# A change to a kernel

A Trainium2 kernel in raw Bass. Each change is traced through the code before it is run; then its result is given, and at the end why.

## The inputs

From the reference program:

~~~python
kernel_name = 'mk_seq_preln_d1_jaxref_r4_0e1c33'
~~~

The reference program's inputs, by name, type and shape:

~~~text
L0_attn_x: float32 [4, 2048, 256]
L0_attn_Wq: float32 [256, 256]
L0_attn_Wm: float32 [256, 256]
L0_attn_W1: float32 [256, 512]
L0_attn_W2: float32 [512, 256]
L0_attn_g1: float32 [256]
L0_attn_b1: float32 [256]
L0_attn_g2: float32 [256]
L0_attn_b2: float32 [256]
L0_ffn_sim_matrix: float32 [256, 8]
L0_ffn_gates: float32 [8]
L0_ffn_q_proj: float32 [8, 256, 128]
L0_ffn_k_proj: float32 [8, 256, 128]
L0_ffn_v_proj: float32 [8, 256, 128]
L0_ffn_o_proj: float32 [8, 128, 256]
~~~

## The kernel

This version passes the check below. Parts that the changes do not touch are left out, as marked.

~~~python
from contextlib import ExitStack
import concourse.bass as bass
from concourse import mybir
ALU = mybir.AluOpType
ACT = mybir.ActivationFunctionType
F32 = mybir.dt.float32
F32R = mybir.dt.float32r
AX_X = mybir.AxisListType.X
P = 128
TILES = 4
BLOCK = P * TILES
LN_EPS = 1e-5
# ... lines 13 to 24 left out
def value(n):
    return n.register * n.mul + n.off if isinstance(n, Affine) else n
class Blk:
# ... lines 28 to 36 left out
    def turn(self):
        return self.b * (self.per_batch // 2) + self.j // 2
    def plus(self, k):
        j = self.j + k
        b = self.b + j // self.per_batch if not 0 <= j < self.per_batch else self.b
        if isinstance(b, int) and b >= self.batches:
            return None
        return Blk(b, j % self.per_batch, self.batches, self.per_batch)
class Flag:
    def __init__(self, sem, per, ahead=0):
        self.sem, self.per, self.ahead = sem, per, ahead
    def at(self, n, k=None):
        return value((n + self.ahead) * self.per + (self.per if k is None else k))
    def grant(self, eng):
        eng.sem_inc(self.sem, self.ahead * self.per)
def settle(eng, paces):
    eng.sem_inc(paces[eng.engine])
def loop_blocks(eng, batches, per_batch, body):
    with eng.Fori(0, batches - 1, 1) as b:
        for j in range(per_batch):
            own = Affine(eng.snap(b + (j + 1)), 1, -(j + 1))
            body(Blk(own, j, batches, per_batch))
    for j in range(per_batch):
        body(Blk(batches - 1, j, batches, per_batch))
# ... lines 61 to 63 left out
    def sb(self, name, shape, dt=F32):
        return self.stack.enter_context(self.nc.sbuf_tensor(self.prefix + name, shape, dt))
# ... lines 66 to 69 left out
    def flag(self, name, per, ahead=0):
        return Flag(self.sem(name), per, ahead)
def rows(dram, blk, width):
    return dram[bass.ds(value(blk.s * BLOCK), BLOCK), :].rearrange("(t p) c -> p t c", p=P)
def product(eng, out, pairs, begin=True, end=True):
    n = 3 * len(pairs)
    i = 0
    for (ah, al), (bh, bl) in pairs:
        for a, b in ((ah, bl), (ah, bh), (al, bh)):
            last = eng.matmul(out, a, b, start=(begin and i == 0), stop=(end and i == n - 1))
            i += 1
    return last
def stage1(nc, t, d):
    B, NB, C = d["B"], d["NB"], d["C"]
    H = 8
    with ExitStack() as st:
# ... lines 86 to 95 left out
        negmur = c.sb("negmur", [P, 2, TILES])
        hT_hi = c.sb("hT_hi", [P, 2, BLOCK], F32R)
# ... lines 98 to 104 stand in the diff
        wq_hi = c.sb("wq_hi", [P, 2, C], F32R)
        wq_lo = c.sb("wq_lo", [P, 2, C], F32R)
        wm = c.sb("wm", [P, 2, C])
        w1 = c.sb("w1", [P, 2, 2 * C])
# ... lines 109 to 113 left out
        gT = c.sb("gT", [P, 2, C])
# ... lines 115 to 117 left out
        gw_st_hi = c.sb("gw_st_hi", [P, 2, 2 * C], F32R)
        gw_st_lo = c.sb("gw_st_lo", [P, 2, 2 * C], F32R)
# ... lines 120 to 125 left out
        qp = [c.ps(f"qp{i}", [P, 2, C]) for i in range(2)]
        kvp = [c.ps(f"kvp{i}", [P, 2, C]) for i in range(2)]
        misc = [c.ps(f"misc{i}", [P, 2 * C]) for i in range(2)]
# ... lines 129 to 131 left out
        x_in = [c.flag(f"x_in{i}", 16) for i in range(2)]
# ... lines 133 to 143 left out
        h_ready = c.flag("h_ready", TILES)
        base_ready = c.flag("base_ready", TILES)
        base_out = [c.flag(f"base_out{i}", 16) for i in range(2)]
        transposed = c.flag("transposed", 2)
        hi_ready = c.flag("hi_ready", 2)
        lo_ready = c.flag("lo_ready", 2)
        q_done = c.flag("q_done", 2)
        neg_ready = c.flag("neg_ready", 2)
        q_copied = c.flag("q_copied", 2)
        exp_ready = c.flag("exp_ready", 2)
# ... lines 154 to 160 stand in the diff
        g_done = c.flag("g_done", 1)
        gT_done = c.flag("gT_done", 1)
        gT_copied = c.flag("gT_copied", 1)
        gw_done = c.flag("gw_done", 2)
        fold_hi = c.flag("fold_hi", 3)
        fold_lo = c.flag("fold_lo", 3, ahead=1)
        fold_out = c.flag("fold_out", 16 * 5, ahead=1)
        x2d, feat2d, base2d = t["x2d"], t["feat"], t["base"]
        paces = {e.engine: c.sem(f"pace_{k}") for k, e in enumerate((nc.sync, nc.gpsimd, nc.vector))}
        with nc.Block() as block:
            @block.sync
            def _(sp):
# ... lines 173 to 177 left out
                for k in (0, 1):
                    blk = first.plus(k)
                    sp.dma_start(x[:, blk.par, :, :], rows(x2d, blk, C)).then_inc(x_in[blk.par].sem, 16)
# ... lines 181 to 183 left out
                sp.dma_start(w1[:, :, :], t["W1"].rearrange("(h p) n -> p h n", p=P)).then_inc(small_in, 16)
                sp.dma_start(w2_raw[:, :, :], t["W2"].rearrange("(h p) n -> p h n", p=P)).then_inc(small_in, 16)
                E, D = d["E"], d["D"]
                for k, name in enumerate(("Wqe", "Wke", "Wve")):
                    for half in range(2):
                        dst = w_raw[:, half * E * 3 * D:(half + 1) * E * 3 * D].rearrange("p (e n) -> p e n", e=E)
                        sp.dma_start(dst[:, :, k * D:(k + 1) * D],
# ... lines 191 to 209 stand in the diff
                        sp.wait_ge(fold_hi.sem, fold_hi.at(blk.b))
                        settle(sp, paces)
                        sp.wait_ge(fold_lo.sem, fold_lo.at(blk.b))
                        settle(sp, paces)
# ... lines 214 to 217 left out
                        sp.dma_start(t["gw_hi"][r, :], gw_st_hi[:, :, :].bitcast(F32).rearrange("p h n -> p (h n)")).then_inc(fold_out.sem, 16)
                        sp.dma_start(t["gw_lo"][r, :], gw_st_lo[:, :, :].bitcast(F32).rearrange("p h n -> p (h n)")).then_inc(fold_out.sem, 16)
                loop_blocks(sp, B, NB, body)
                turns = B * NB // 2
                for par in range(2):
                    sp.wait_ge(base_out[par].sem, base_out[par].at(turns - 1))
                    sp.wait_ge(feat_out[par].sem, feat_out[par].at(turns - 1))
                sp.wait_ge(fold_out.sem, fold_out.at(B - 1))
                settle(sp, paces)
            @block.gpsimd
            def _(pool):
                summed.grant(pool)
# ... lines 230 to 238 left out
                for k in range(4):
                    pool.wait_ge(consts, 7 + k)
# ... lines 241 to 246 stand in the diff
                    pool.tensor_scalar(negmu[:, p, :], mv[:, p, :, 0], -1.0, None, ALU.mult).then_inc(pool_small.sem, 1)
                    pool.wait_ge(pool_small.sem, pool_small.at(blk.s, 1))
                    pool.tensor_tensor(rstd[:, p, :], ve[:, p, :], t["minus_half"][:, 0:TILES], ALU.pow).then_inc(pool_small.sem, 1)
                    pool.wait_ge(pool_small.sem, pool_small.at(blk.s, 3))
                    settle(pool, paces)
                    pool.tensor_scalar(rstd1[:, p, :], rstd[:, p, :], 1.0, None, ALU.add).then_inc(pool_small.sem, 1)
# ... lines 253 to 260 stand in the diff
                pool.tensor_scalar(simn[:, 0, :], simn[:, 1, :], NORM_EPS, None, ALU.max).then_inc(gate_pool, 1)
                pool.wait_ge(gate_pool, 2)
                pool.tensor_tensor(simn[:, 2, :], simn[:, 0, :], t["minus_one"][:, 0:8], ALU.pow).then_inc(gate_pool, 1)
                pool.wait_ge(gate_act, 1)
                pool.tensor_scalar(gates[:, 0, :], gates[:, 1, :], 1.0, None, ALU.add).then_inc(gate_pool, 1)
                pool.wait_ge(gate_pool, 4)
                pool.tensor_tensor(t["sig"][:, :], gates[:, 0, :], t["minus_one"][:, 0:8], ALU.pow).then_inc(gate_pool, 1)
# ... lines 268 to 278 stand in the diff
                        cols = bass.ds(value(blk.s * n), n)
                        pool.tensor_copy(hi[:, cols], raw[:, cols]).then_inc(w_split.sem, 1)
                        parts.append((raw[:, cols], hi[:, cols], lo[:, cols]))
# ... lines 282 to 295 stand in the diff
                fold_lo.grant(dve)
# ... lines 297 to 300 left out
                def moments(blk):
                    p = blk.par
                    dve.wait_ge(x_in[p].sem, x_in[p].at(blk.turn))
                    for i in range(TILES):
                        dve.bn_stats(stats[:, p, i, :], x[:, p, i, :]).then_inc(st_ready.sem, 1)
                    dve.wait_ge(st_ready.sem, st_ready.at(blk.s))
                    settle(dve, paces)
                    for i in range(TILES):
                        dve.bn_aggr(mv[:, p, i, :], stats[:, p, i, :]).then_inc(mv_ready.sem, 1)
# ... lines 310 to 315 stand in the diff
                def split_low(blk):
                    for half in range(2):
# ... lines 318 to 331 stand in the diff
                moments(first.plus(1))
                normalise(first)
                normalise(first.plus(1))
# ... lines 335 to 339 left out
                dve.tensor_copy(simn[:, 0, :], misc[0][:, 0:8]).then_inc(gate_dve, 1)
# ... lines 341 to 348 left out
                split_low(first)
# ... lines 350 to 378 stand in the diff
            def _(act):
                def split_high(blk):
# ... lines 381 to 393 stand in the diff
                def residual(blk):
# ... lines 395 to 400 stand in the diff
                act.wait_ge(small_in, 16 * 5)
# ... lines 402 to 418 stand in the diff
                        act.activation(ks_st[:, :], misc[0][:, 0:C], ACT.Copy).then_inc(ks_copied.sem, 1)
                        act.wait_ge(g_done.sem, g_done.at(blk.b))
# ... lines 421 to 441 stand in the diff
                        cols = slice(i * P, (i + 1) * P)
                        last = product(pe, qp[i // 2][:, i % 2, :],
                                       [((hT_hi[:, hf, cols], hT_lo[:, hf, cols]), (wq_hi[:, hf, :], wq_lo[:, hf, :]))
                                        for hf in range(2)])
                        if i % 2:
                            last.then_inc(q_done.sem, 1)
# ... lines 448 to 450 left out
                for half in range(2):
                    last = pe.matmul(misc[0][:, 0:8], ones[:, :], simsq[:, half, :], start=(half == 0), stop=(half == 1))
# ... lines 453 to 479 stand in the diff
                    pe.wait_ge(kv_masked.sem, kv_masked.at(blk.b))
                    for half in range(2):
                        last = pe.matmul(misc[1][:, half * C:(half + 1) * C], kvT[:, half, :], wm[:, half, :], start=True, stop=True)
                    last.then_inc(g_done.sem, 1)
                    for nh in range(2):
                        for half in range(2):
# ... lines 486 to 497 stand in the diff
    W3 = 3 * D
    CH = TILES * E
    with ExitStack() as st:
        c = Ctx(nc, st, "b_")
        feat = c.sb("feat", [P, 2, TILES, C])
# ... lines 503 to 537 left out
        before = c.sb("before", [P, E, E])
# ... lines 539 to 554 left out
        F = [c.ps(f"F{i}", [P, BLOCK]) for i in range(4)]
# ... lines 556 to 607 left out
        first = Blk(0, 0, B, NB)
# ... lines 609 to 613 left out
        paces = {e.engine: c.sem(f"pace_{k}") for k, e in enumerate((nc.sync, nc.gpsimd, nc.vector))}
        with nc.Block() as block:
            @block.sync
            def _(sp):
                for g in (*x1_out, *route_out, *v_out, *qk_out):
                    g.grant(sp)
                def load_feat(blk):
                    sp.dma_start(feat[:, blk.par, :, :], rows(t["feat"], blk, C)).then_inc(feat_in[blk.par].sem, 16)
                def load_base(blk):
                    sp.dma_start(base[:, blk.par, :, :], rows(t["base"], blk, C)).then_inc(base_in[blk.par].sem, 16)
# ... lines 624 to 635 left out
                load_feat(first.plus(1))
                load_base(first.plus(1))
                for dst, name in ((g1b, "g1"), (g2b, "g2"), (b1b, "b1"), (b2b, "b2")):
                    sp.dma_start(dst[:, :], t[name].partition_broadcast(P)).then_inc(setup_in, 16)
                def body(blk):
                    nxt, after = blk.plus(1), blk.plus(2)
                    if after is not None:
                        sp.wait_ge(fz_ready.sem, fz_ready.at(blk.s))
                        settle(sp, paces)
                        load_feat(after)
                        sp.wait_ge(res_ready.sem, res_ready.at(blk.s))
                        settle(sp, paces)
                        load_base(after)
                    if blk.j == NB - 2 and after is not None:
                        sp.wait_ge(prod_ready.sem, prod_ready.at(nxt.s))
                        settle(sp, paces)
                        load_ksum(after.b)
                        sp.wait_ge(hid_done.sem, hid_done.at(nxt.s))
                        settle(sp, paces)
                        load_fold(after.b)
                    sp.wait_ge(v_lo_ready.sem, v_lo_ready.at(blk.s))
                    settle(sp, paces)
                    sp.dma_start(rows(t["v_hi"], blk, D), v_hi[:, blk.par, :, :].bitcast(F32)).then_inc(v_out[blk.par].sem, 16)
                    sp.dma_start(rows(t["v_lo"], blk, D), v_lo[:, blk.par, :, :].bitcast(F32)).then_inc(v_out[blk.par].sem, 16)
                    cols = bass.ds(value(blk.s * BLOCK), BLOCK)
                    for name, src, ready in (("T_hi", qk_hi, qk_hi_ready), ("T_lo", qk_lo, qk_lo_ready)):
                        sp.wait_ge(ready.sem, ready.at(blk.s))
                        settle(sp, paces)
                        for i, w in enumerate("qk"):
                            sp.dma_start(t[w + name][:, cols], src[:, blk.par, i, :].bitcast(F32)).then_inc(qk_out[blk.par].sem, 16)
                    if nxt is not None:
                        store_front(nxt)
                def store_front(blk):
                    sp.wait_ge(x1_steps.sem, x1_steps.at(blk.s))
                    settle(sp, paces)
                    sp.dma_start(rows(t["x1"], blk, C), x1[:, blk.par, :, :]).then_inc(x1_out[blk.par].sem, 16)
                    sp.wait_ge(route_ready.sem, route_ready.at(blk.s))
                    settle(sp, paces)
                    sp.dma_start(rows(t["route"], blk, E), route[:, blk.par, :, :]).then_inc(route_out[blk.par].sem, 16)
                store_front(first)
                loop_blocks(sp, B, NB, body)
                for par in range(2):
                    for g in (x1_out, route_out, v_out, qk_out):
                        sp.wait_ge(g[par].sem, g[par].at(turns - 1))
                        settle(sp, paces)
            @block.gpsimd
            def _(pool):
                v_lo_ready.grant(pool)
                route_ready.grant(pool)
                pool.memset(before[:, :, :], 1.0).then_inc(setup, 1)
                pool.wait_ge(setup, 1)
                pool.affine_select(out=before[:, :, :], in_=before[:, :, :], compare_op=ALU.is_gt, fill=0.0, base=0,
                                   pattern=[[1, E], [-1, E]], channel_multiplier=0).then_inc(setup, 1)
                pool.wait_ge(setup, 2)
                pool.tensor_scalar(notbefore[:, :, :], before[:, :, :], -1.0, 1.0, ALU.mult, ALU.add).then_inc(setup, 1)
                pool.wait_ge(setup_in, 64)
                pool.tensor_tensor(b12[:, :], b1b[:, :], b2b[:, :], ALU.add).then_inc(setup, 1)
                pool.wait_ge(setup, 4)
                def ksum_product(blk):
                    pool.wait_ge(feat_in[blk.par].sem, feat_in[blk.par].at(blk.turn))
# ... lines 696 to 700 left out
                def normalise_feat(blk):
                    pool.wait_ge(den_ready.sem, den_ready.at(blk.s))
                    settle(pool, paces)
                    pool.tensor_scalar(den[:, 1, :], den[:, 0, :], ATTN_EPS, None, ALU.add).then_inc(z_steps.sem, 1)
# ... lines 705 to 710 left out
                def residual(blk):
                    pool.wait_ge(base_in[blk.par].sem, base_in[blk.par].at(blk.turn))
                    pool.wait_ge(x1_out[blk.par].sem, x1_out[blk.par].at(blk.turn - 1))
                    pool.tensor_tensor(x1[:, blk.par, :, :], base[:, blk.par, :, :],
                                       b12[:, :].unsqueeze(1).to_broadcast([P, TILES, C]), ALU.add).then_inc(res_ready.sem, 1)
                def rstds(blk, n):
                    pool.wait_ge(mv_ready.sem, mv_ready.at(blk.s, (n + 1) * TILES))
                    settle(pool, paces)
                    pool.tensor_scalar(ve[:, n, :], mv[:, n, :, 1], LN_EPS, None, ALU.add).then_inc(rstd_steps.sem, 1)
# ... lines 720 to 729 left out
                    pool.tensor_tensor(nrm[:, 1, :], nrm[:, 0, :], t["half"][:, 0:TILES], ALU.pow).then_inc(rn_steps.sem, 1)
# ... lines 731 to 737 left out
                def routing(blk):
# ... lines 739 to 743 left out
                    pool.tensor_tensor(halves[:, :, 0:4], expo[:, 1, :, 0:4], expo[:, 1, :, 4:8], ALU.add).then_inc(route_steps.sem, 1)
                    pool.wait_ge(route_steps.sem, route_steps.at(blk.s, 2))
                    pool.tensor_tensor(halves[:, :, 4:6], halves[:, :, 0:2], halves[:, :, 2:4], ALU.add).then_inc(route_steps.sem, 1)
                    pool.wait_ge(route_steps.sem, route_steps.at(blk.s, 3))
                    pool.tensor_tensor(total[:, 0, :], halves[:, :, 4], halves[:, :, 5], ALU.add).then_inc(route_steps.sem, 1)
# ... lines 749 to 751 left out
                    pool.wait_ge(route_out[p].sem, route_out[p].at(blk.turn - 1))
                    pool.tensor_tensor(route[:, p, :, :], expo[:, 1, :, :],
                                       total[:, 1, :].unsqueeze(2).to_broadcast([P, TILES, E]), ALU.mult).then_inc(route_ready.sem, 1)
                def v_low(blk, i):
                    p = blk.par
                    if i == 0:
                        pool.wait_ge(v_out[p].sem, v_out[p].at(blk.turn - 1))
# ... lines 759 to 770 left out
                def body(blk):
                    nxt, after = blk.plus(1), blk.plus(2)
# ... lines 773 to 789 left out
            def _(act):
                def f_high(blk):
                    for half in range(2):
                        act.wait_ge(f_transposed.sem, f_transposed.at(blk.s, half + 1))
                        act.activation(fT_hi[:, half, :], F[half][:, :], ACT.Copy).then_inc(f_hi.sem, 1)
# ... lines 795 to 803 left out
                def h2_high(blk):
                    for half in range(2):
                        act.wait_ge(h2_transposed.sem, h2_transposed.at(blk.s, half + 1))
                        act.activation(h2T_hi[:, blk.par, half, :], F[2 + half][:, :], ACT.Copy).then_inc(h2_hi.sem, 1)
# ... lines 808 to 827 left out
                def body(blk):
                    nxt, after = blk.plus(1), blk.plus(2)
                    if nxt is not None:
                        for k in range(4):
                            hidden_high(nxt, k)
                        normalise_x1(nxt)
                    v_high(blk, 0)
                    v_high(blk, 1)
                    if nxt is not None:
                        h2_high(nxt)
                        gate_exp(nxt)
                    v_high(blk, 2)
                    v_high(blk, 3)
                    if after is not None:
                        f_high(after)
                    qk_high(blk)
                loop_blocks(act, B, NB, body)
            @block.vector
            def _(dve):
# ... lines 847 to 858 left out
                def moments(blk, n, i):
                    if n == 0:
                        dve.wait_ge(msg_done.sem, msg_done.at(blk.s, i // 2 + 1))
                    elif n == 1:
                        dve.wait_ge(mlp_done.sem, mlp_done.at(blk.s, i // 2 + 1))
                    else:
                        dve.wait_ge(x1_steps.sem, x1_steps.at(blk.s, TILES + i + 1))
                    src = (msg[i], mlp[i], x1[:, blk.par, i, :])[n]
                    dve.bn_stats(stats[:, n, i, :], src).then_inc(st_ready.sem, 1)
# ... lines 868 to 1005 left out
                def body(blk):
                    nxt, after = blk.plus(1), blk.plus(2)
                    for k in range(CH):
                        if nxt is not None:
                            front(nxt, k)
                        if k == 20 and after is not None:
                            denominators(after)
                        combine(blk, k)
                    if after is not None:
                        f_low(after, 0)
                        f_low(after, 1)
                    dve.wait_ge(qk_out[blk.par].sem, qk_out[blk.par].at(blk.turn - 1))
                    qk_low(blk)
                loop_blocks(dve, B, NB, body)
            @block.tensor
            def _(pe):
# ... lines 1022 to 1025 left out
                def f_transpose(blk):
# ... lines 1027 to 1029 left out
                    for half in range(2):
                        for i in range(TILES):
                            last = pe.transpose(F[half][:, i * P:(i + 1) * P], fz[:, i, half * P:(half + 1) * P], ident[:, :])
                        last.then_inc(f_transposed.sem, 1)
                def message(blk):
                    pe.wait_ge(f_lo.sem, f_lo.at(blk.s))
                    pe.wait_ge(fold_in.sem, fold_in.at(blk.b))
                    for i in range(TILES):
                        cols = slice(i * P, (i + 1) * P)
                        last = product(pe, F[2 + i // 2][:, (i % 2) * C:(i % 2 + 1) * C],
# ... lines 1040 to 1048 left out
                def mlp(blk, bank):
                    pe.wait_ge(h_lo.sem, h_lo.at(blk.s))
                    for i in (2 * bank, 2 * bank + 1):
                        cols = slice(i * P, (i + 1) * P)
                        last = product(pe, F[bank][:, (i % 2) * C:(i % 2 + 1) * C],
                                       [(split(hid_hi, hid_lo, k, cols), split(t["w2_hi"], t["w2_lo"], k)) for k in range(4)])
                    last.then_inc(mlp_done.sem, 1)
                def h2_transpose(blk):
                    for half in range(2):
                        for i in range(TILES):
                            pe.wait_ge(h2_ready.sem, h2_ready.at(blk.s, i + 1))
                            last = pe.transpose(F[2 + half][:, i * P:(i + 1) * P], h2[:, i, half * P:(half + 1) * P], ident[:, :])
                        last.then_inc(h2_transposed.sem, 1)
                def gate(blk):
                    pe.wait_ge(h2_lo.sem, h2_lo.at(blk.s))
                    for i in range(TILES):
                        cols = slice(i * P, (i + 1) * P)
                        last = product(pe, F[i // 2][:, (i % 2) * C:(i % 2 + 1) * C],
# ... lines 1067 to 1078 left out
                def qk_transpose(blk):
                    for i in range(TILES):
                        pe.wait_ge(combined.sem, combined.at(blk.s, last_of_tile(i) + 1))
                        for k in range(2):
                            last = pe.transpose(F[2 + k][:, i * P:(i + 1) * P], acc[:, i, k * D:(k + 1) * D], ident[:, :])
# ... lines 1084 to 1102 left out
                def body(blk):
                    nxt, after = blk.plus(1), blk.plus(2)
                    for k in range(CH):
                        if nxt is not None:
                            front(nxt, k)
                        expert(blk, k)
                    if after is not None:
                        f_transpose(after)
                    qk_transpose(blk)
                loop_blocks(pe, B, NB, body)
class Tally:
    def __init__(self, sem, counts, ahead=0):
        self.sem, self.counts, self.ahead = sem, counts, ahead
    def at(self, blk, k=None):
        within = sum(self.counts[:blk.j]) + (self.counts[blk.j] if k is None else k)
        return value((blk.b + self.ahead) * sum(self.counts) + within)
    def grant(self, eng):
        eng.sem_inc(self.sem, self.ahead * sum(self.counts))
def stage3(nc, t, d):
    B, NB, C, E, D = d["B"], d["NB"], d["C"], d["E"], d["D"]
# ... lines 1123 to 1125 left out
    OUTS = TILES * GROUPS
# ... lines 1127 to 1147 left out
        for at, e in enumerate(own):
# ... lines 1149 to 1168 left out
        for at, e in enumerate(order):
# ... lines 1170 to 1176 left out
    with ExitStack() as st:
# ... lines 1178 to 1202 left out
        T_BANKS = [*T, Y[1]]
# ... lines 1204 to 1226 left out
        summed = c.flag("summed", OUTS, ahead=1)
# ... lines 1228 to 1230 left out
        first = Blk(0, 0, B, NB)
# ... lines 1232 to 1234 left out
        paces = {e.engine: c.sem(f"pace_{k}") for k, e in enumerate((nc.sync, nc.gpsimd, nc.vector))}
# ... lines 1236 to 1298 left out
                def body(blk):
                    p = blk.par
                    pool.wait_ge(rsum_ready.sem, rsum_ready.at(blk.s))
                    pool.tensor_tensor(rsum[:, 1, :], rsum[:, 0, :], t["minus_one"][:, 0:TILES], ALU.pow).then_inc(rinv_ready.sem, 1)
                    pool.wait_ge(rinv_ready.sem, rinv_ready.at(blk.s))
                    pool.wait_ge(x1_in[p].sem, x1_in[p].at(blk.turn))
                    pool.wait_ge(summed.sem, summed.at(blk.s - 1))
                    pool.tensor_tensor(weight[:, p, :, :], route[:, p, :, :],
                                       rsum[:, 1, :].unsqueeze(2).to_broadcast([P, TILES, E]), ALU.mult).then_inc(weight_ready.sem, 1)
                    for q in range(OUTS):
                        i = tile_group(q // 2 * 2 + 1)[0]
                        pool.wait_ge(scaled.sem, scaled.at(blk.s, q + 1))
                        pool.wait_ge(added.sem, added.at(blk.s, q))
                        pool.tensor_tensor(x1[:, p, i, :], x1[:, p, i, :], term[:, q % 4, :], ALU.add).then_inc(added.sem, 1)
# ... lines 1313 to 1340 left out
                def body(blk):
                    nxt = blk.plus(1)
                    for what, k in events_act(blk, nxt):
                        if what == "X":
                            exponentials(nxt, k)
                        if what == "O" and k % 2 == 1:
                            project(blk, k)
                        if what == "T":
                            lo = max(0, k - (counts[blk.j] - TILES)) * P
                            act.wait_ge(p_transposed.sem, p_transposed.at(blk, k + 1))
                            act.wait_ge(pv_done.sem, pv_done.at(blk, max(0, k - 2)))
                            act.activation(pT_hi[:, k % 3, lo:], T_BANKS[k % 3][:, lo:], ACT.Copy).then_inc(p_hi.sem, 1)
                        if what == "V" and k == counts[blk.j] - 1:
                            act.wait_ge(pv_done.sem, pv_done.at(blk))
                            act.activation(oT_hi[:, :], Y[0][:, :], ACT.Copy).then_inc(o_hi.sem, 1)
# ... lines 1356 to 1394 left out
                def body(blk):
                    nxt = blk.plus(1)
                    row_sums(blk)
                    for what, k in events(blk, nxt):
                        if what == "S":
                            scores(nxt, k)
                        if what == "T":
                            lo = max(0, k - (counts[blk.j] - TILES)) * P
                            dve.wait_ge(p_hi.sem, p_hi.at(blk, k + 1))
                            dve.tensor_tensor(pT_lo[:, k % 3, lo:], T_BANKS[k % 3][:, lo:], pT_hi[:, k % 3, lo:].bitcast(F32),
                                              ALU.subtract).then_inc(p_lo.sem, 1)
                        if what == "V" and k == counts[blk.j] - 1:
                            dve.wait_ge(o_hi.sem, o_hi.at(blk.s))
                            dve.tensor_tensor(oT_lo[:, :], Y[0][:, :], oT_hi[:, :].bitcast(F32), ALU.subtract).then_inc(o_lo.sem, 1)
                        if what == "O" and k % 2 == 0:
                            project(blk, k)
# ... lines 1411 to 1464 left out
                def body(blk):
                    nxt = blk.plus(1)
                    for what, k in events(blk, nxt):
                        if what == "S":
                            scores(nxt, k)
                        if what == "T":
                            transpose(blk, k)
                        if what == "V":
                            values(blk, k)
                        if what == "O":
                            project(blk, k)
# ... lines 1476 to 1480 left out
    N, C = d["B"] * d["NB"] * BLOCK, d["C"]
# ... lines 1482 to 1497 left out
        t["half"] = c.sb("half", [P, 32])
# ... lines 1499 to 1532 left out
~~~

## The check

Each version is built for the chip and then run in the instruction-level simulator with its race detector on. The run must end, and the outputs must be finite and agree with the reference within bounds. A version can fail by a data race, a semaphore race, a deadlock, NaN or inf, wrong values, a read of memory that it has not written, or a refusal by the build. The simulator fills memory that was never written with NaN and refuses most reads of bytes that still belong to an earlier tile. The race detector takes semaphore waits and drains, with what follows from them, as order. Queue order serves between TensorE's matmuls and transposes, except in the row-tile case below; on another engine it does not order a compute instruction's write after an earlier compute instruction's read, whatever the distance. It also counts as data races, when nothing orders them, two engines on one PSUM bank and 32-partition quadrant, reads included; two matmuls from different row tiles of one tiling mode into one bank and quadrant; and two Pool instructions in which different Q7 cores both read or both write the same 16 partitions, the cores being counted from each operand's start partition. A wait on an engine's compute instruction covers its earlier compute instructions. Most reads of SBUF or PSUM bytes last written under another tensor's name are refused, padding included.

## Change 1, to the kernel above

~~~diff
--- before.py
+++ after.py
@@ -98,7 +98,7 @@
         hT_lo = c.sb("hT_lo", [P, 2, BLOCK], F32R)
         negpart = c.sb("negpart", [P, 2, 2, C])
         expneg = c.sb("expneg", [P, 2, 2, C])
-        q = c.sb("q", [P, TILES, C])
+        q = c.sb("q", [P, 2, TILES, C])
         feat = c.sb("feat", [P, 2, TILES, C])
         fsum = c.sb("fsum", [P, TILES, C])
         wq_raw = c.sb("wq_raw", [P, 2, C])
@@ -154,7 +154,7 @@
         feat_ready = c.flag("feat_ready", 2)
         feat_out = [c.flag(f"feat_out{i}", 16, ahead=1) for i in range(2)]
         summed = c.flag("summed", 1, ahead=1)
-        kv_done = c.flag("kv_done", 1)
+        kv_read = c.flag("kv_read", 1)
         kv_masked = c.flag("kv_masked", 2)
         ks_done = c.flag("ks_done", 1, ahead=1)
         ks_copied = c.flag("ks_copied", 1)
@@ -191,19 +191,34 @@
                                      t[name][:, half * P:(half + 1) * P, :].rearrange("e p n -> p e n")).then_inc(raw_in, 16)
                 sp.dma_start(w_raw[:, 6 * E * D:].rearrange("p (e n) -> p e n", e=E),
                              t["Woe"].rearrange("e p n -> p e n")).then_inc(raw_in, 16)
-                def body(blk):
-                    after = blk.plus(2)
-                    if after is not None:
-                        sp.wait_ge(h_ready.sem, h_ready.at(blk.s))
-                        sp.wait_ge(base_ready.sem, base_ready.at(blk.s))
-                        settle(sp, paces)
-                        sp.dma_start(x[:, blk.par, :, :], rows(x2d, after, C)).then_inc(x_in[blk.par].sem, 16)
+                def load_x(blk):
+                    before = blk.plus(-2)
+                    sp.wait_ge(h_ready.sem, h_ready.at(before.s))
+                    settle(sp, paces)
+                    sp.wait_ge(base_ready.sem, base_ready.at(before.s))
+                    settle(sp, paces)
+                    sp.dma_start(x[:, blk.par, :, :], rows(x2d, blk, C)).then_inc(x_in[blk.par].sem, 16)
+                def store_base(blk):
                     sp.wait_ge(base_ready.sem, base_ready.at(blk.s))
                     settle(sp, paces)
                     sp.dma_start(rows(base2d, blk, C), base[:, blk.par, :, :]).then_inc(base_out[blk.par].sem, 16)
+                def store_feat(blk):
                     sp.wait_ge(feat_ready.sem, feat_ready.at(blk.s))
                     settle(sp, paces)
                     sp.dma_start(rows(feat2d, blk, C), feat[:, blk.par, :, :]).then_inc(feat_out[blk.par].sem, 16)
+                for k in (0, 1):
+                    store_base(first.plus(k))
+                    load_x(first.plus(k + 2))
+                store_base(first.plus(2))
+                store_feat(first)
+                store_feat(first.plus(1))
+                def body(blk):
+                    if blk.plus(4) is not None:
+                        load_x(blk.plus(4))
+                    if blk.plus(3) is not None:
+                        store_base(blk.plus(3))
+                    if blk.plus(2) is not None:
+                        store_feat(blk.plus(2))
                     if blk.j == NB - 1:
                         sp.wait_ge(ks_copied.sem, ks_copied.at(blk.b))
                         settle(sp, paces)
@@ -241,6 +256,9 @@
                     pool.memset(headmask[32 * k:32 * k + 32, 32 * k:32 * k + 32], 1.0).then_inc(consts, 1)
                 def row_scales(blk):
                     p = blk.par
+                    if not (isinstance(blk.s, int) and blk.s < 2):
+                        pool.wait_ge(h_ready.sem, h_ready.at(blk.s - 2))
+                        pool.wait_ge(base_ready.sem, base_ready.at(blk.s - 2))
                     pool.wait_ge(mv_ready.sem, mv_ready.at(blk.s))
                     settle(pool, paces)
                     pool.tensor_scalar(ve[:, p, :], mv[:, p, :, 1], LN_EPS, None, ALU.add).then_inc(pool_small.sem, 1)
@@ -253,8 +271,8 @@
                     pool.tensor_tensor(negmur[:, p, :], negmu[:, p, :], rstd[:, p, :], ALU.mult).then_inc(pool_small.sem, 1)
                 first = Blk(0, 0, B, NB)
                 pool.wait_ge(consts, 11)
-                row_scales(first)
-                row_scales(first.plus(1))
+                for k in range(3):
+                    row_scales(first.plus(k))
                 pool.wait_ge(gate_dve, 2)
                 pool.tensor_tensor(simn[:, 1, :], simn[:, 0, :], t["half"][:, 0:8], ALU.pow).then_inc(gate_pool, 1)
                 pool.wait_ge(gate_pool, 1)
@@ -268,11 +286,16 @@
                 pool.wait_ge(raw_in, 16 * 7)
                 wqkv_raw, wo_raw = w_raw[:, 0:6 * d["E"] * d["D"]], w_raw[:, 6 * d["E"] * d["D"]:]
                 def body(blk):
-                    after = blk.plus(2)
-                    if after is not None:
-                        pool.wait_ge(h_ready.sem, h_ready.at(blk.s))
-                        pool.wait_ge(base_ready.sem, base_ready.at(blk.s))
-                        row_scales(after)
+                    if blk.plus(3) is not None:
+                        row_scales(blk.plus(3))
+                    pool.wait_ge(feat_ready.sem, feat_ready.at(blk.s))
+                    if blk.j == 0:
+                        pool.wait_ge(ks_done.sem, ks_done.at(blk.b - 1))
+                        settle(pool, paces)
+                        pool.tensor_copy(fsum[:, :, :], feat[:, blk.par, :, :]).then_inc(summed.sem, 1)
+                    else:
+                        pool.wait_ge(summed.sem, summed.at(blk.s - 1))
+                        pool.tensor_tensor(fsum[:, :, :], fsum[:, :, :], feat[:, blk.par, :, :], ALU.add).then_inc(summed.sem, 1)
                     parts = []
                     for raw, hi, lo in ((wqkv_raw, t["wqkv_hi"], t["wqkv_lo"]), (wo_raw, t["wo_hi"], t["wo_lo"])):
                         n = raw.shape[1] // (B * NB)
@@ -282,14 +305,6 @@
                     for k, (raw, hi, lo) in enumerate(parts):
                         pool.wait_ge(w_split.sem, w_split.at(blk.s, k + 1))
                         pool.tensor_tensor(lo, raw, hi.bitcast(F32), ALU.subtract).then_inc(w_split.sem, 1)
-                    pool.wait_ge(feat_ready.sem, feat_ready.at(blk.s))
-                    if blk.j == 0:
-                        pool.wait_ge(ks_done.sem, ks_done.at(blk.b - 1))
-                        settle(pool, paces)
-                        pool.tensor_copy(fsum[:, :, :], feat[:, blk.par, :, :]).then_inc(summed.sem, 1)
-                    else:
-                        pool.wait_ge(summed.sem, summed.at(blk.s - 1))
-                        pool.tensor_tensor(fsum[:, :, :], fsum[:, :, :], feat[:, blk.par, :, :], ALU.add).then_inc(summed.sem, 1)
                 loop_blocks(pool, B, NB, body)
             @block.vector
             def _(dve):
@@ -310,6 +325,8 @@
                 def normalise(blk):
                     p = blk.par
                     dve.wait_ge(pool_small.sem, pool_small.at(blk.s))
+                    if not (isinstance(blk.s, int) and blk.s < 2):
+                        dve.wait_ge(transposed.sem, transposed.at(blk.s - 2))
                     for i in range(TILES):
                         dve.tensor_scalar(h[:, p, i, :], x[:, p, i, :], mv[:, p, i, 0:1], rstd[:, p, i:i + 1],
                                           ALU.subtract, ALU.mult).then_inc(h_ready.sem, 1)
@@ -318,14 +335,15 @@
                         dve.wait_ge(hi_ready.sem, hi_ready.at(blk.s, half + 1))
                         dve.tensor_tensor(hT_lo[:, half, :], trp[half][:, :], hT_hi[:, half, :].bitcast(F32),
                                           ALU.subtract).then_inc(lo_ready.sem, 1)
-                def features(blk, slot_waits=True):
-                    if slot_waits:
+                def features(blk):
+                    if not (isinstance(blk.s, int) and blk.s < 2):
                         dve.wait_ge(feat_out[blk.par].sem, feat_out[blk.par].at(blk.turn - 1))
                         dve.wait_ge(summed.sem, summed.at(blk.s - 2))
+                        dve.wait_ge(kv_read.sem, kv_read.at(blk.s - 2))
                     for bank in range(2):
                         dve.wait_ge(exp_ready.sem, exp_ready.at(blk.s, bank + 1))
                         dve.scalar_tensor_tensor(out=feat[:, blk.par, 2 * bank:2 * bank + 2, :],
-                                                 in0=q[:, 2 * bank:2 * bank + 2, :], scalar=0.0,
+                                                 in0=q[:, blk.par, 2 * bank:2 * bank + 2, :], scalar=0.0,
                                                  in1=expneg[:, bank, :, :], op0=ALU.max, op1=ALU.add).then_inc(feat_ready.sem, 1)
                 first = Blk(0, 0, B, NB)
                 moments(first)
@@ -350,29 +368,34 @@
                 dve.tensor_copy(t["w2_hi"][:, :, :], w2_raw[:, :, :]).then_inc(w2_split, 1)
                 dve.wait_ge(w2_split, 2)
                 dve.tensor_tensor(t["w2_lo"][:, :, :], w2_raw[:, :, :], t["w2_hi"][:, :, :].bitcast(F32), ALU.subtract).then_inc(w2_split, 1)
-                features(first, slot_waits=False)
+                features(first)
+                moments(first.plus(2))
+                split_low(first.plus(1))
+                normalise(first.plus(2))
+                features(first.plus(1))
                 def body(blk):
-                    nxt, after = blk.plus(1), blk.plus(2)
-                    if nxt is not None:
-                        split_low(nxt)
+                    after, coming = blk.plus(2), blk.plus(3)
+                    if coming is not None:
+                        moments(coming)
                     if after is not None:
-                        moments(after)
-                    if nxt is not None:
-                        features(nxt)
-                    if after is not None:
-                        dve.wait_ge(transposed.sem, transposed.at(blk.s))
-                        normalise(after)
+                        split_low(after)
                     if blk.j == NB - 1:
-                        dve.wait_ge(kv_done.sem, kv_done.at(blk.b))
+                        dve.wait_ge(kv_read.sem, kv_read.at(blk.s))
                         for half in range(2):
                             dve.tensor_tensor(kvT[:, half, :], kvp[half][:, 0, half * P:(half + 1) * P], headmask[:, :],
                                               ALU.mult).then_inc(kv_masked.sem, 1)
+                    if coming is not None:
+                        normalise(coming)
+                    if blk.j == NB - 1:
                         dve.wait_ge(fold_out.sem, fold_out.at(blk.b - 1))
                         dve.wait_ge(fold_hi.sem, fold_hi.at(blk.b, 1))
                         dve.tensor_tensor(g_st_lo[:, :], misc[1][:, :], g_st_hi[:, :].bitcast(F32), ALU.subtract).then_inc(fold_lo.sem, 1)
-                        for half, bank in enumerate((misc[0][:, :], kvp[1][:, :, :].rearrange("p a n -> p (a n)"))):
+                    if after is not None:
+                        features(after)
+                    if blk.j == NB - 1:
+                        for half in range(2):
                             dve.wait_ge(fold_hi.sem, fold_hi.at(blk.b, 2 + half))
-                            dve.tensor_tensor(gw_st_lo[:, half, :], bank, gw_st_hi[:, half, :].bitcast(F32),
+                            dve.tensor_tensor(gw_st_lo[:, half, :], misc[half][:, :], gw_st_hi[:, half, :].bitcast(F32),
                                               ALU.subtract).then_inc(fold_lo.sem, 1)
                 loop_blocks(dve, B, NB, body)
             @block.scalar
@@ -381,13 +404,15 @@
                     for half in range(2):
                         act.wait_ge(transposed.sem, transposed.at(blk.s, half + 1))
                         act.activation(hT_hi[:, half, :], trp[half][:, :], ACT.Copy).then_inc(hi_ready.sem, 1)
-                def exps(blk, slot_waits=True):
+                def exps(blk):
                     for bank in range(2):
                         act.wait_ge(q_done.sem, q_done.at(blk.s, bank + 1))
-                        if slot_waits:
+                        if bank == 0 and not (isinstance(blk.s, int) and blk.s < 2):
+                            act.wait_ge(kv_read.sem, kv_read.at(blk.s - 2))
+                        if not (isinstance(blk.s, int) and blk.s == 0):
                             act.wait_ge(feat_ready.sem, feat_ready.at(blk.s - 1, bank + 1))
                         act.activation(negpart[:, bank, :, :], qp[bank][:, :, :], ACT.Relu, scale=-1.0).then_inc(neg_ready.sem, 1)
-                        act.activation(q[:, 2 * bank:2 * bank + 2, :], qp[bank][:, :, :], ACT.Copy).then_inc(q_copied.sem, 1)
+                        act.activation(q[:, blk.par, 2 * bank:2 * bank + 2, :], qp[bank][:, :, :], ACT.Copy).then_inc(q_copied.sem, 1)
                         act.wait_ge(neg_ready.sem, neg_ready.at(blk.s, bank + 1))
                         act.wait_ge(q_copied.sem, q_copied.at(blk.s, bank + 1))
                         act.activation(expneg[:, bank, :, :], negpart[:, bank, :, :], ACT.Exp, scale=-1.0).then_inc(exp_ready.sem, 1)
@@ -395,6 +420,8 @@
                     p = blk.par
                     act.wait_ge(pool_small.sem, pool_small.at(blk.s))
                     act.wait_ge(x_in[p].sem, x_in[p].at(blk.turn))
+                    if not (isinstance(blk.s, int) and blk.s < 2):
+                        act.wait_ge(base_out[p].sem, base_out[p].at(blk.turn - 1))
                     for i in range(TILES):
                         act.activation(base[:, p, i, :], x[:, p, i, :], ACT.Identity, scale=rstd1[:, p, i:i + 1],
                                        bias=negmur[:, p, i:i + 1]).then_inc(base_ready.sem, 1)
@@ -402,17 +429,16 @@
                 act.activation(gates[:, 1, :], gates[:, 0, :], ACT.Exp, scale=-1.0).then_inc(gate_act, 1)
                 first = Blk(0, 0, B, NB)
                 split_high(first)
-                exps(first, slot_waits=False)
+                exps(first)
                 residual(first)
+                split_high(first.plus(1))
+                exps(first.plus(1))
                 residual(first.plus(1))
+                residual(first.plus(2))
                 def body(blk):
-                    nxt, after = blk.plus(1), blk.plus(2)
-                    if nxt is not None:
-                        split_high(nxt)
-                        exps(nxt)
+                    after = blk.plus(2)
                     if after is not None:
-                        act.wait_ge(base_out[blk.par].sem, base_out[blk.par].at(blk.turn))
-                        residual(after)
+                        split_high(after)
                     if blk.j == NB - 1:
                         act.wait_ge(fold_out.sem, fold_out.at(blk.b - 1))
                         act.wait_ge(ks_done.sem, ks_done.at(blk.b))
@@ -421,21 +447,30 @@
                         act.activation(g_st_hi[:, :], misc[1][:, :], ACT.Copy).then_inc(fold_hi.sem, 1)
                         act.wait_ge(gT_done.sem, gT_done.at(blk.b))
                         act.activation(gT[:, :, :], kvp[0][:, :, :], ACT.Copy).then_inc(gT_copied.sem, 1)
-                        for half, bank in enumerate((misc[0][:, :], kvp[1][:, :, :].rearrange("p a n -> p (a n)"))):
+                    if after is not None:
+                        exps(after)
+                    if blk.j == NB - 1:
+                        for half in range(2):
                             act.wait_ge(gw_done.sem, gw_done.at(blk.b, half + 1))
-                            act.activation(gw_st_hi[:, half, :], bank, ACT.Copy).then_inc(fold_hi.sem, 1)
+                            act.activation(gw_st_hi[:, half, :], misc[half][:, :], ACT.Copy).then_inc(fold_hi.sem, 1)
+                    if blk.plus(3) is not None:
+                        residual(blk.plus(3))
                 loop_blocks(act, B, NB, body)
             @block.tensor
             def _(pe):
                 ks_done.grant(pe)
                 ident = t["ident"]
                 def transposes(blk):
+                    if not (isinstance(blk.s, int) and blk.s == 0):
+                        pe.wait_ge(lo_ready.sem, lo_ready.at(blk.s - 1))
                     for half in range(2):
                         for i in range(TILES):
                             pe.wait_ge(h_ready.sem, h_ready.at(blk.s, i + 1))
                             last = pe.transpose(trp[half][:, i * P:(i + 1) * P], h[:, blk.par, i, half * P:(half + 1) * P], ident[:, :])
                         last.then_inc(transposed.sem, 1)
                 def project_q(blk):
+                    if not (isinstance(blk.s, int) and blk.s == 0):
+                        pe.wait_ge(exp_ready.sem, exp_ready.at(blk.s - 1))
                     for half in range(2):
                         pe.wait_ge(lo_ready.sem, lo_ready.at(blk.s, half + 1))
                     for i in range(TILES):
@@ -453,27 +488,18 @@
                 last.then_inc(gate_pe, 1)
                 transposes(first)
                 project_q(first)
-                def body(blk):
-                    nxt = blk.plus(1)
-                    if nxt is not None:
-                        pe.wait_ge(lo_ready.sem, lo_ready.at(blk.s))
-                        transposes(nxt)
-                    if blk.j == 0:
-                        pe.wait_ge(fold_lo.sem, fold_lo.at(blk.b - 1))
-                    for i in range(TILES):
+                transposes(first.plus(1))
+                project_q(first.plus(1))
+                def values_keys(blk, tiles):
+                    for i in tiles:
                         pe.wait_ge(feat_ready.sem, feat_ready.at(blk.s, i // 2 + 1))
                         for half in range(2):
-                            last = pe.matmul(kvp[half][:, 0, :], q[:, i, half * P:(half + 1) * P], feat[:, blk.par, i, :],
+                            last = pe.matmul(kvp[half][:, 0, :], q[:, blk.par, i, half * P:(half + 1) * P], feat[:, blk.par, i, :],
                                              start=(blk.j == 0 and i == 0), stop=(blk.j == NB - 1 and i == TILES - 1))
-                    if blk.j == NB - 1:
-                        last.then_inc(kv_done.sem, 1)
-                    if nxt is not None:
-                        pe.wait_ge(exp_ready.sem, exp_ready.at(blk.s))
-                        project_q(nxt)
-                    if blk.j == NB - 1:
-                        fold(blk)
+                    return last
                 def fold(blk):
                     pe.wait_ge(summed.sem, summed.at(blk.s))
+                    pe.wait_ge(fold_lo.sem, fold_lo.at(blk.b - 1))
                     for i in range(TILES):
                         last = pe.matmul(misc[0][:, 0:C], ones[:, :], fsum[:, i, :], start=(i == 0), stop=(i == TILES - 1))
                     last.then_inc(ks_done.sem, 1)
@@ -486,12 +512,28 @@
                             last = pe.matmul(kvp[0][:, nh, half * P:(half + 1) * P], wm[:, half, nh * P:(nh + 1) * P],
                                              kvT[:, half, :], start=True, stop=True)
                     last.then_inc(gT_done.sem, 1)
+                def fold_hidden(blk):
                     pe.wait_ge(gT_copied.sem, gT_copied.at(blk.b))
                     pe.wait_ge(ks_copied.sem, ks_copied.at(blk.b))
-                    for half, bank in enumerate((misc[0][:, :], kvp[1][:, :, :].rearrange("p a n -> p (a n)"))):
+                    pe.wait_ge(fold_lo.sem, fold_lo.at(blk.b, 1))
+                    for half in range(2):
                         for nh in range(2):
-                            last = pe.matmul(bank, gT[:, nh, half * P:(half + 1) * P], w1[:, nh, :], start=(nh == 0), stop=(nh == 1))
+                            last = pe.matmul(misc[half][:, :], gT[:, nh, half * P:(half + 1) * P], w1[:, nh, :],
+                                             start=(nh == 0), stop=(nh == 1))
                         last.then_inc(gw_done.sem, 1)
+                def body(blk):
+                    after = blk.plus(2)
+                    values_keys(blk, (0, 1))
+                    if after is not None:
+                        transposes(after)
+                    last = values_keys(blk, (2, 3))
+                    last.then_inc(kv_read.sem, 1)
+                    if blk.j == NB - 1:
+                        fold(blk)
+                    if after is not None:
+                        project_q(after)
+                    if blk.j == NB - 1:
+                        fold_hidden(blk)
                 loop_blocks(pe, B, NB, body)
 def stage2(nc, t, d):
     B, NB, C, E, D = d["B"], d["NB"], d["C"], d["E"], d["D"]
~~~

### Trace

1. The hunks, in order.
- `q` grows from [P, TILES, C] to [P, 2, TILES, C], one slot per parity.
- `kv_done` (one per batch) becomes `kv_read` (one per block).
- sp: `load_x`, `store_base` and `store_feat`. The preamble stores base 0, 1, 2 and feat 0, 1 and loads x 2, 3. The body loads blk+4, stores base blk+3 and feat blk+2.
- pool `row_scales`: waits on `h_ready` and `base_ready` of s-2 for s >= 2. The preamble runs it for 0, 1 and 2, and the body for blk+3. The `fsum` work moves ahead of the weight split.
- dve: `normalise` waits for `transposed`(s-2), and `features` waits for `kv_read`(s-2). The preamble gains moments(2), split_low(1), normalise(2) and features(1). The body runs further ahead. The gw banks become `misc[half]`.
- act: `exps` waits for `kv_read`(s-2) and `residual` for `base_out`. The preamble gains split_high(1), exps(1) and residual(2). The body is reordered.
- pe: waits move into `transposes` and `project_q`. The preamble gains block 1. `values_keys`, `fold` and `fold_hidden` are split apart, and gw goes into `misc[0]` and `misc[1]`.

2. The `q` slots. `exps`(2) writes `q[:, 0]`. Its earlier readers are `features`(0) and `values_keys`(0). `act.wait_ge(kv_read.sem, kv_read.at(blk.s - 2))` waits for value 1, and `feat_ready.at(1, bank + 1)` covers the dve read, since it is a later dve instruction. `negpart` and `expneg` are rewritten only after `feat_ready`(s-1), which follows `exp_ready`(s-1). The `q` hazards close.

3. `feat`. `features`(2) overwrites slot 0, last read by the store, by pool and by PE. The waits are `feat_out[0].at(0)` = 32 (grant 16 plus 16), `summed.at(0)` = 2 and `kv_read.at(0)` = 1. All three readers are covered.

4. x, `mv` and `rstd`. `load_x`(3) waits for `h_ready`(1) = 8 and `base_ready`(1) = 8. Then `moments`(3) on `x_in[1]` = 32 follows residual(1), which waited for all of `pool_small`(1), so pool has finished reading `mv[:, 1]`. `row_scales`(3) waits for the same two flags before rewriting `rstd`, `rstd1` and `negmur`. Closed.

5. PSUM. `transposes`(s) waits for all of `lo_ready`(s-1), which follows both reads of `trp`. `project_q`(s) waits for `exp_ready`(s-1), which follows the act reads of `qp`. `hT_hi` is rewritten after `transposed`(s), and PE issues transposes(s) after project_q(s-1), whose completion that wait covers. `misc[1]` holds g until `fold_lo.at(b, 1)` = 3(b+1)+1, which follows both its reads. `misc[0]` is released by `ks_copied`. The next batch's fold waits for `fold_lo.at(b-1)`, and for b = 0 that is 3, the grant. `kvp[0]` is free once `fold_hidden` has waited for `gT_copied`, ahead of the next `values_keys`. No bank is shared by two engines unordered.

6. Indices. `blk.plus(4)` inside the Fori returns at most b+1 if NB is at least 4, but would reach b+2 if NB were 2. NB's value is left out, so nothing is concluded from it.

7. Steady-state deadlock, taking NB = 4, block 3. PE `fold`(3) needs `summed`(3). Pool reaches it after `row_scales`(6), which needs `base_ready`(4) (end of act body 1) and `mv_ready`(6). `moments`(6) opens dve body 3 and needs `load_x`(6), first in sp body 2. The mask needs `kv_read`(3), which PE issues before `fold`. `project_q`(5) needs `lo_ready`(5), which dve gives before the mask. `residual`(6) comes last on act, after `gw_done`, and only sp body 3's `store_base`(6) and later steps need it. The loop has no cycle.

8. The preamble. Pool's order is now row_scales(0), (1), (2), then `pool.wait_ge(gate_dve, 2)` and the three `simn` steps that bring `gate_pool` to 3. row_scales(2) waits for `h_ready`(0) = 4, for `base_ready`(0) = 4 and for `mv_ready`(2) = 12. Can these be met before pool does any gate work?
- `mv_ready`(2) comes from `moments(first.plus(2))`, which dve issues after `features(first)`, after the w2 split, after `split_low(first)`, and so after lines 341 to 348.
- `base_ready`(0) comes from residual(first), after exps(first), which needs `q_done`(0), which needs `lo_ready`(0) from `split_low(first)`, again behind lines 341 to 348.

9. Does act itself close a cycle? Before `activation(gates[:, 1, :], gates[:, 0, :], ACT.Exp...)` it waits only on `small_in`. That input does not come from pool, so there is no cycle through act's gate line.

10. Does dve wait for pool's gate work in lines 341 to 348? Those lines are left out, but the printed lines narrow it. Dve copies the column sums into `simn[:, 0, :]` at line 340. Pool raises them to one half, clamps them and writes the reciprocal norm to `simn[:, 2, :]`. `simn` is a stage 1 name. After that write pool's remaining code is printed and never reads it: gates, `sig`, weight split, row scales, `fsum`. Act's remaining code and PE's code after `gate_pe` are printed or in the diff, and neither reads `simn`. Dve from `split_low(first)` on is printed or in the diff, and does not read it. The only place for its consumer is dve's lines 341 to 348, right after the copy. A correct reader there has to wait for `gate_pool` >= 3.

11. Following that gives the cycle. Pool sits in row_scales(2) with `gate_pool` = 0. Dve sits between line 340 and `split_low(first)`, waiting for `gate_pool`. Act and PE stop for want of `lo_ready`(0), so `base_ready` stays 0. `mv_ready` stays at 8 against the 12 needed. Before the change pool ran only row_scales(0) and (1), which need `mv_ready` 4 and 8. Both moments precede line 335 on dve, so the gate work followed freely. No timing resolves this cycle, since engine queues issue in order and a blocked wait holds what is behind it.

12. Weighing. The hazards in slots and banks close, and the steady loop advances. The preamble puts pool's gate arithmetic behind a row scale that needs dve's third moments and act's first residual, both of which lie behind the omitted dve lines where the gate result must be consumed. The exact wait is unseen, but the printed dataflow leaves no other place for the reader. The forecast is a deadlock at start-up, on every schedule, ahead of any value being compared.

Verdict before the run: it deadlocks (chance of passing: 12 in 100).

### Result

The version deadlocked.

~~~text
DeadlockException: Deadlock detected!
simulate(): machine quiescent with 10 timeline(s) still parked — deadlock:
  Core 0: ACT waits for PE, PE waits for DVE, DVE waits for PL, PL waits for ACT.
  The program has branches, so an instruction said to be still to come may never run.
  Core 0: ACT is stuck at I-1143 (Activation, kernel.py:414): a_q_done (Sem123) is 0 and must be >= 1. PE I-1515 (Matmult, kernel.py:79) would add 1, but comes 12 instructions after I-1503, where PE is stuck; 15 more instructions would add to it.
  Core 0: PE is stuck at I-1503 (EventSemaphore, just before kernel.py:79): a_lo_ready (Sem122) is 0 and must be >= 1. DVE I-799 (TensorTensor, kernel.py:336) would add 1, but comes 5 instructions after I-791, where DVE is stuck; 15 more instructions would add to it.
  Core 0: DVE is stuck at I-791 (TensorTensor, kernel.py:361): a_gate_pool (Sem109) is 0 and must be >= 3. PL I-384 (TensorTensor, kernel.py:277) would add 1, but comes 7 instructions after I-374, where PL is stuck; 4 more instructions would add to it.
  Core 0: PL is stuck at I-374 (EventSemaphore, just before kernel.py:264): a_base_ready (Sem117) is 0 and must be >= 4. ACT I-1156 (Activation, 
~~~

## Trying a fix

Steps 8 to 11 found this cycle: PL at a_base_ready 0 (needs 4), DVE at a_gate_pool 0 (needs 3), PE at a_lo_ready, ACT at a_q_done; the message is cut after PL's count. The repair issues `row_scales` for block 2 behind pool's gate work.

~~~diff
--- before.py
+++ after.py
@@ -272,6 +272,6 @@
                 first = Blk(0, 0, B, NB)
                 pool.wait_ge(consts, 11)
-                for k in range(3):
-                    row_scales(first.plus(k))
+                row_scales(first)
+                row_scales(first.plus(1))
                 pool.wait_ge(gate_dve, 2)
                 pool.tensor_tensor(simn[:, 1, :], simn[:, 0, :], t["half"][:, 0:8], ALU.pow).then_inc(gate_pool, 1)
@@ -284,4 +284,5 @@
                 pool.wait_ge(gate_pool, 4)
                 pool.tensor_tensor(t["sig"][:, :], gates[:, 0, :], t["minus_one"][:, 0:8], ALU.pow).then_inc(gate_pool, 1)
+                row_scales(first.plus(2))
                 pool.wait_ge(raw_in, 16 * 7)
                 wqkv_raw, wo_raw = w_raw[:, 0:6 * d["E"] * d["D"]], w_raw[:, 6 * d["E"] * d["D"]:]
~~~

Pool's gate steps now need only the first two blocks' moments, `gate_dve` and `gate_act`. DVE then reaches `split_low(first)`, and block 2's row scales still precede `row_scales(3)`, with every count unchanged. `normalise(2)` and `residual(2)` wait for them, but the sources of `mv_ready(2)` and `base_ready(0)` come earlier. The remaining risk is a later race or cycle hidden by the early stop, or a small NB in `plus(4)`; the printed waits appear to close, so a pass is likely. Chance of passing: 86 in 100.

The patched version passed the check.

The run confirms that the start-up cycle is gone and that the simulator found no later fault; the patched version was not run on a chip. The patch cures the fault and adds no wait. It gives up block 2's row scales ahead of the gate work. "Pool's gate steps now need only" leaves out `pool.wait_ge(consts, 11)`. A place right after the `simn[:, 2, :]` write would likely serve too; no run tested it.

## Why change 1 failed

A wait that cannot be met holds the later work on its engine, by queue order, and the Trainium skill's page on debugging hangs lists an unsatisfiable set of semaphore waits as a cause of hangs. Before the change, Pool ran `row_scales` for only two blocks ahead of the gate work, and neither waited for `base_ready`. A chip would hang too (not run).

The trace in hindsight. The forecast was right, and by the true cause. Steps 8 to 11 decided it, and they hold.

Step 10 rested on left-out DVE lines and inferred the wait from who could read `simn`; the message confirms it. The counts of `mv_ready` that steps 8 and 11 give as needed rest on a declaration that is left out; the 8 that it reaches follows from the printed increments. Step 6 left NB open. The patched version keeps the steady loop and slot waits of steps 2 to 7, and it passed, so the check accepts those.

To carry over. When a preamble is extended by one more block, list what that block's new waits need on the other engines, and check that none of it lies behind work that the same engine issues only later, such as its part of a one-time setup handshake.
